# A change to a kernel

A Trainium2 kernel in raw Bass. Each change is traced through the code before it is run; then its result is given, and at the end why.

## The inputs

From the reference program:

~~~python
kernel_name = 'mk_recurrent_d1_jaxref_r4_50f541'
~~~

The reference program's inputs, by name, type and shape:

~~~text
L0_attn_hidden_states: float32 [1, 2048, 1024]
L0_attn_W_in: float32 [4096, 1024]
L0_attn_conv_w: float32 [2048, 4]
L0_attn_conv_b: float32 [2048]
L0_attn_W_x: float32 [96, 2048]
L0_attn_W_dt: float32 [2048, 64]
L0_attn_b_dt: float32 [2048]
L0_attn_A_log: float32 [2048, 16]
L0_attn_D: float32 [2048]
L0_attn_W_out: float32 [1024, 2048]
L0_ffn_gate_q: int32 [2752, 1024]
L0_ffn_gate_scale: float32 [2752]
L0_ffn_gate_A: float32 [1024, 32]
L0_ffn_gate_B: float32 [32, 2752]
L0_ffn_up_q: int32 [2752, 1024]
L0_ffn_up_scale: float32 [2752]
L0_ffn_up_A: float32 [1024, 32]
L0_ffn_up_B: float32 [32, 2752]
L0_ffn_down_q: int32 [1024, 2752]
L0_ffn_down_scale: float32 [1024]
L0_ffn_down_A: float32 [2752, 32]
L0_ffn_down_B: float32 [32, 1024]
~~~

## The kernel

This version passes the check below. Parts that the changes do not touch are left out, as marked.

~~~python
from contextlib import ExitStack
import concourse.bass as bass
from concourse import mybir
F32 = mybir.dt.float32
F16 = mybir.dt.float16
I32 = mybir.dt.int32
ALU = mybir.AluOpType
ACT = mybir.ActivationFunctionType
AX = mybir.AxisListType
P = 128
L, H, DI, N, R, K, I, LR = 2048, 1024, 2048, 16, 64, 4, 2752, 32
T = 512
C = L // T
TT = L // P
TPC = T // P
HK = H // P
# ... lines 17 to 21 left out
S3 = R + 2 * N
# ... lines 23 to 25 left out
LEAD = 1
SEMAPHORES = (
# ... lines 28 to 30 left out
    "s_const s_gsc s_dec s_dub s_inj s_scan s_carry s_turn s_sum s_ev s_acc s_yt s_yev s_gate s_yhi s_parts s_ug0 s_ug1 "
    "s_ys0 s_ys1 s_u15 s_bb0 s_bb1 s_bb2 s_bb3 s_dt0 s_dt1 s_du0 s_du1 s_wq0 s_wq1 s_bt0 s_bt1 s_conv s_g s_u s_scg "
    "s_scu s_lg s_lu s_ex s_sg s_h s_hi s_lo s_hs0 s_hs1 z_in z_sc z_hi z_lo z_mm z_ex z_g z_st0 z_st1 c_in q_cv c_st "
    "d_raw d_up d_al d_bl d_hc0 d_hc1 d_pa d_hah d_hal d_pd d_sc d_lr d_ex d_f d_fs0 d_fs1 w_sc w_hi w_lo "
# ... lines 35 to 40 stand in the diff
EARLY = C
FF0 = GATES - EARLY
UNITS = IT * C
LAST_I = IT - 2
# ... lines 45 to 52 left out
ADDS = TPC - 1
G_SCALE = WS / LR_SCALE
HA_SLOT = (DOWN0 + 4, DOWN0 + 5) + tuple(DOWN0 + 4 * t for t in range(2, TT))
# ... lines 56 to 58 left out
def mixer_kernel(nc, x, win, convw, convb, wx, wdt, bdt, alog, dskip, wout, gu_q, g_scale, u_scale,
# ... lines 60 to 62 left out
    with whole:
# ... lines 64 to 86 left out
        aneg = sb(whole, "aneg", [P, DT, N])
        cT = sb(whole, "cT", [P, TT, N])
# ... lines 89 to 91 left out
        bb = sb(whole, "bb", [P, N // 2, T])
# ... lines 93 to 96 left out
        def region(base, first, shape, dt=F32):
# ... lines 98 to 106 left out
            elif len(shape) == 3:
# ... lines 108 to 118 left out
        ev, _ = region(work, ev_at, (T,))
# ... lines 120 to 133 left out
        z_in, z_sc, z_hi, z_lo, z_mm, z_ex, z_g = (sem("z_" + a) for a in "in sc hi lo mm ex g".split())
        inj = sb(whole, "inj", [P, RING, J, T])
        with ExitStack() as st:
# ... lines 137 to 152 left out
            al, at = region(inj_flat, at, (DT, N))
# ... lines 154 to 156 left out
            btb = btb_all[0:N, :, :]
# ... lines 158 to 184 left out
            groups = ((0, R), (R, N), (R + N, N))
            (f_const, f_nv, f_sd, f_xn, f_tp, f_xh, f_xl, f_sc, f_hi, f_lo, f_z, f_mm, f_cv, f_e, f_u, f_wx,
             f_hl, f_hs, f_sm, f_rv, f_rq, f_rm, f_tt, f_ts, f_tl, f_bt, f_pre, f_mx, f_nab, f_ex, f_ln, f_dt, f_a, f_b, f_ap,
             f_bl, f_bs, f_du, f_ru, f_dv) = (sem("f_" + a) for a in (
                "const nv sd xn tp xh xl sc hi lo z mm cv e u wx hl hs sm rv rq rm tt ts tl bt pre mx nab ex ln dt a b ap "
# ... lines 190 to 196 left out
            def place(u):
                return divmod(u, DT)
            def fresh(w):
                return w // 3 + 1
            def again(u):
                return sum(v % 3 == u % 3 for v in range(DT, u + 1))
# ... lines 203 to 208 left out
            def misc_free(eng, m):
                if m >= 2:
                    c, r = divmod(m - 2, DT + 2)
                    if r == 0:
                        eng.wait_ge(f_tl, LEAD + c + 1)
                    elif r == 1:
# ... lines 215 to 219 left out
            with nc.Block() as block:
                @block.sync
                def _(sp):
# ... lines 223 to 237 left out
                    def store_u(u):
                        c, w = divmod(u, DT)
# ... lines 240 to 278 left out
                    for dst, src in ((ident, ident_in), (wx_sb, wx), (cw, convw), (cb, convb), (bd, bdt), (al, alog),
                                     (dsk, dskip)):
                        sp.dma_start(dst[:], src).then_inc(f_const, 16)
# ... lines 282 to 290 left out
                    for u in range(LAST + 2):
# ... lines 292 to 296 left out
                        elif u + 2 < LAST:
# ... lines 298 to 366 left out
                def _(act):
# ... lines 368 to 378 left out
                    def high(h):
                        i, half = divmod(h, 2)
# ... lines 381 to 389 left out
                    def turn_ts(c):
# ... lines 391 to 397 left out
                        act.activation(btb[:, c % 2, :], misc[1][0:N, :], ACT.Copy).then_inc(f_ts, 1)
# ... lines 399 to 508 left out
                def _(v):
# ... lines 510 to 513 left out
                    def gather(c):
# ... lines 515 to 518 left out
                        v.tensor_scalar(var[:, :, :], mv[:, :, 1:2], 1e-5, None, ALU.add).then_inc(f_nv, 1)
# ... lines 520 to 522 left out
                    def scaled(c, t):
# ... lines 524 to 526 left out
                        v.tensor_scalar(xn[:, i % 2, :], xt[:, t, :], mv[:, t, 0:1], rstd[:, t, :],
                                        ALU.subtract, ALU.mult).then_inc(f_xn, 1)
# ... lines 529 to 534 left out
                    def conv(u):
# ... lines 536 to 538 left out
                        v.tensor_scalar(xc[:, b, :], src[:, :], cw[:, w, K - 1:K], cb[:, w:w + 1],
                                        ALU.mult, ALU.add).then_inc(f_cv, 1)
                        for s in range(1, K):
                            v.wait_ge(f_cv, LEAD + u * 5 + s)
                            v.scalar_tensor_tensor(xc[:, b, s:T], src[:, 0:T - s], cw[:, w, K - 1 - s:K - s],
                                                   xc[:, b, s:T], ALU.mult, ALU.add).then_inc(f_cv, 1)
# ... lines 545 to 548 left out
                        v.tensor_tensor(xc[:, b, 0:K - 1], xc[:, b, 0:K - 1], corr[:, c % 2, w, :], ALU.add).then_inc(f_cv, 1)
                    def silu(u):
# ... lines 551 to 554 left out
                        v.scalar_tensor_tensor(ub[:, u % 3, :], main[u % 3][:, :], 1.0, xc[:, u % 2, :],
                                               ALU.add, ALU.mult).then_inc(f_u, 1)
# ... lines 557 to 560 left out
                    def squares(c):
                        v.wait_ge(f_sm, LEAD + c + 1)
                        v.tensor_tensor(sq[:, :, :], sm[:, :, :], sm[:, :, :], ALU.mult).then_inc(f_rv, 1)
# ... lines 564 to 585 left out
                    def negative(c, w):
# ... lines 587 to 600 left out
                        v.scalar_tensor_tensor(ab[:, k % 2, w % J, :], mx[k % 3][:, w % J, :], -2.0 if c == C - 1 else -2.0 * WS, pre[:, :],
                                               ALU.mult, ALU.add).then_inc(f_nab, 1)
                    def dt_sum(g):
                        k = (C - 1) * G + g
                        v.wait_ge(f_ln, LEAD + k + 1)
                        v.scalar_tensor_tensor(mx[k % 3][:, :, :], mx[k % 3][:, :, :], 1.0 / WS, ab[:, k % 2, :, :],
                                               ALU.mult, ALU.add).then_inc(f_dv, 1)
                    def gate(u):
# ... lines 609 to 612 left out
                        v.scalar_tensor_tensor(gout[:, u % 2, :], ex[:, :], 1.0, bank[(u + 1) % 2][:, :],
                                               ALU.add, ALU.mult).then_inc(z_g, 1)
                    def low_low(r):
                        m, c = divmod(r, C)
                        v.wait_ge(f_xh, LEAD + 2 * TT + r + 1)
                        dst = xa[LR:2 * LR, m, c * T:(c + 1) * T]
# ... lines 619 to 635 left out
                    v.tensor_scalar(cw[:, :, :], cw[:, :, :], 0.5 / WS, None, ALU.mult).then_inc(f_z, 1)
                    v.tensor_scalar(cb[:, :], cb[:, :], 0.5, None, ALU.mult).then_inc(f_z, 1)
                    v.tensor_scalar(bdw[:, :], bd[:, :], WS, None, ALU.mult).then_inc(f_z, 1)
# ... lines 639 to 707 left out
                def _(pool):
# ... lines 709 to 712 left out
                    def head(k):
# ... lines 714 to 724 left out
                        pool.tensor_tensor(taps[:, 0, :, :], taps[:, 0, :, :], taps[:, 1, :, :], ALU.add).then_inc(f_hl, 1)
# ... lines 726 to 739 left out
                    for u in range(LAST + 2):
# ... lines 741 to 747 left out
                        if c == C - 1 and q < 12 and q % 3 == 1:
# ... lines 749 to 754 left out
                            pool.tensor_tensor(reload[1], reload[0], reload[1], ALU.mult).then_inc(f_du, 1)
# ... lines 756 to 768 left out
                def _(pe):
                    def turn_x(h):
# ... lines 771 to 773 left out
                        for k in range(4):
                            mm = pe.transpose(xtp[h % 2][:, k, :], xn[:, i % 2, (4 * half + k) * P:(4 * half + k + 1) * P],
                                              ident[:, :])
                        mm.then_inc(f_tp, 1)
                    def unit(u):
# ... lines 779 to 786 left out
                        for k in range(HK):
                            for part, side in ((0, 0), (0, 1), (1, 0)):
                                mm = pe.matmul(main[u % 3][:, :], ww[:, u % 3, part, k * P:(k + 1) * P], xx[:, c, side, k, :],
                                               start=(k == 0 and part + side == 0), stop=(k == HK - 1 and part == 1))
                        mm.then_inc(f_mm, 1)
                    def w_x(u):
# ... lines 793 to 797 left out
                        for t in range(TPC):
                            mm = pe.matmul(ssm[:, t * S3:(t + 1) * S3], ub[:, u % 3, t * P:(t + 1) * P], wx_sb[:, w, :],
                                           start=False, stop=False, skip_group_check=True)
                        mm.then_inc(f_wx, 1)
                    def turn_sm(c):
                        pe.wait_ge(f_rm, LEAD + 4 * c + 3)
                        misc_free(pe, (DT + 2) * c)
                        for t in range(TPC):
                            mm = pe.transpose(misc[0][:, t * P:(t + 1) * P], tsd[:, t, :], ident[:, :])
                        mm.then_inc(f_tt, 1)
                        misc_free(pe, (DT + 2) * c + 1)
                        for t in range(TPC):
                            mm = pe.transpose(misc[1][0:N, t * P:(t + 1) * P], sm[:, t, R:R + N], ident[:, :])
                        mm.then_inc(f_tt, 1)
# ... lines 812 to 821 left out
                    def low_rank(r, a, b):
# ... lines 823 to 828 left out
                        for k in range(a, b):
                            for side, rows in enumerate((4 * LR, 3 * LR)):
                                mm = pe.matmul((xtp0, xtp1)[r % 2][0:rows, :], a4[:, m * HK + k, 0:rows], xx[:, c, side, k, :],
                                               start=(k == 0 and side == 0), stop=(k == HK - 1 and side == 1),
                                               skip_group_check=True)
                        if b == HK:
                            mm.then_inc(f_tp, 1)
                    def gate_product(u, h):
# ... lines 837 to 840 left out
                        for part, side in ((0, 0), (0, 1), (1, 0)):
                            mm = pe.matmul(bank[(u + 1) % 2][:, :], gw[0][:, part, h * P:(h + 1) * P], xx[:, u, side, h, :],
                                           start=(h == 0 and part + side == 0), stop=(h == HK - 1 and part == 1),
                                           skip_group_check=True)
                        if h == HK - 1:
                            mm.then_inc(z_mm, 1)
# ... lines 847 to 879 left out
        with ExitStack() as st:
            ysum = sb(st, "ysum", [P, 2, TPC, T])
            us = sb(st, "us", [P, 2, T])
            gs = sb(st, "gs", [P, 2, T])
            carry = sb(st, "carry", [P, DT, N])
            gsc = sb(st, "gsc", [P, 2, IT])
            turned = (xtp0, xtp1)
            back = misc0
# ... lines 888 to 919 left out
            (s_const, s_gsc, s_dub, s_scan, s_carry, s_turn, s_sum, s_ev, s_acc, s_yt, s_yev, s_gate, s_yhi, s_parts,
             s_u15, s_conv, s_g, s_u, s_scg, s_scu, s_lg, s_lu, s_ex, s_sg, s_h, s_hi, s_lo) = (sem("s_" + a) for a in (
                "const gsc dub scan carry turn sum ev acc yt yev gate yhi parts u15 conv g u scg scu lg lu ex sg h hi lo"
# ... lines 923 to 925 left out
            (d_raw, d_up, d_al, d_bl, d_pa, d_hah, d_hal, d_pd, d_sc, d_lr, d_ex, d_f) = (
# ... lines 927 to 932 left out
            o_mm, o_r, o_out = (sem("o_" + a) for a in "mm r out".split())
# ... lines 934 to 937 left out
            def unit(k):
                if k < LAST_I * C:
                    return divmod(k, C)
# ... lines 941 to 948 left out
            def down_slot(s):
                return divmod(s - DOWN0, 4) if DOWN0 <= s < DOWN0 + 4 * TT else (None, None)
# ... lines 951 to 965 left out
            def out_done(s):
                if s < OUT0 or s >= SLOTS:
# ... lines 968 to 970 left out
            OUT_EPI = {s: out_done(s - 1) for s in range(SLOTS)}
            def results_before(s):
                return sum(len(OUT_EPI[r]) for r in range(s))
            def backs_until(s):
                return sum(at_back(r, 0)[0] is not None for r in range(s + 1))
            def at_back(slot, lag):
                step, n = divmod(slot - lag, N)
                return (step - 1, BACK_AT.index(n)) if 1 <= step < STEPS and n in BACK_AT else (None, None)
            def atleast(eng, s_, count):
                if count > 0:
                    eng.wait_ge(s_, LEAD + count)
            with nc.Block() as block:
                @block.sync
                def _(sp):
# ... lines 985 to 990 left out
                    def load_gate(half, dst):
                        sp.dma_start(dst, win[DT + half // 2, :, half % 2 * T:(half % 2 + 1) * T]).then_inc(z_in, 16)
                    def load_q(m):
                        if m < 2:
                            sp.wait_ge(q_cv, LEAD + IT)
                        atleast(sp, s_conv, m - 1)
# ... lines 997 to 1003 left out
                    def load_us(step, j):
                        c, g = divmod(step, G)
                        gate = (g * J + j) * C + c
                        sp.wait_ge(z_st[gate % 2], LEAD + gate // 2 * 16 + 16)
                        atleast(sp, s_ys[j % 2], (step * 2 + j // 2) * 16)
# ... lines 1009 to 1014 left out
                    def load_hc(tile):
                        ci, tok = divmod(tile, TPC)
# ... lines 1017 to 1033 left out
                    def load_yc(o):
                        ci, tok = divmod(o, TPC)
# ... lines 1036 to 1038 left out
                        elif o == 1:
# ... lines 1040 to 1063 left out
                    for s in range(SLOTS):
                        step, n = divmod(s, N)
                        if s in WO_AT:
                            w = WO_AT.index(s)
                            i, half = divmod(w, 2)
                            if w == 0:
                                sp.wait_ge(c_st, LEAD + 16 * IT)
                            atleast(sp, w_lo, w)
                            sp.dma_start(wor[:, :], wout[i, :, half * T:(half + 1) * T]).then_inc(c_in, 16)
                        if s % 2 == 1 or s == 0:
                            pair = (s + 9) // 2
                            if pair < STEPS * N // 2:
# ... lines 1076 to 1082 left out
                        if EARLY - 1 <= u < GATES:
                            w, c = divmod(u, C)
                            sp.wait_ge(z_g, LEAD + u + 1)
                            sp.dma_start(gs_s[w // J, c, :, w % J, :], gout[:, u % 2, :]).then_inc(z_st[u % 2], 16)
                        if s - 2 in DQ_AT:
                            i = DQ_AT.index(s - 2)
                            sp.wait_ge(q_cv, LEAD + i + 1)
                            sp.dma_start(dw_s[i], dqh[:, :]).then_inc(c_st, 16)
                        if s in DQ_AT:
                            i = DQ_AT.index(s)
                            atleast(sp, q_cv, i)
# ... lines 1094 to 1128 left out
                        if n == 2 and step + 1 < STEPS:
                            nc_, ng = divmod(step + 1, G)
                            b = (step + 1) % 2
                            atleast(sp, s_inj, N * step)
                            atleast(sp, s_dec, N * J * step)
# ... lines 1134 to 1140 left out
                        y_step, j = at_back(s, 3)
                        if y_step is not None:
                            store_y(y_step, j)
                        if s - 2 in WO_AT:
                            w = WO_AT.index(s - 2)
                            i, half = divmod(w, 2)
# ... lines 1147 to 1152 left out
                        y_step, j = at_back(s, 5)
                        if y_step is not None:
                            y_step, j = (y_step, j + 2) if j < 2 else (y_step + 1, j - 2)
                            if y_step < STEPS - 1:
                                load_us(y_step, j)
                        tile, q = down_slot(s)
                        if tile is not None and q == 0 and 1 <= tile < TT - 1:
# ... lines 1160 to 1166 left out
                        if s == DOWN0 + 4 * TT:
                            sp.wait_ge(d_pd, LEAD + HALVES)
                            sp.wait_ge(c_st, LEAD + 16 * IT + 64 * DT)
                            for a in range(4):
                                for part, dst in enumerate((wo_hi, wo_lo)):
                                    sp.dma_start(dst[:, a * 4:a * 4 + 4, :],
# ... lines 1173 to 1184 left out
                        if s == N * (STEPS - 1) + 3:
                            sp.wait_ge(s_inj, LEAD + N * (STEPS - 1))
                            sp.wait_ge(s_dec, LEAD + N * J * (STEPS - 1))
                            sp.dma_start(dub[:, 0, :, :], u_s[G - 1, C - 1]).then_inc(s_u15, 16)
                            sp.dma_start(dtb[:, 0, :, :], gs_s[G - 1, C - 1]).then_inc(s_u15, 16)
                    sp.wait_ge(s_inj, LEAD + SLOTS)
# ... lines 1191 to 1196 left out
                    stored, loaded = results_before(SLOTS - 2), results_before(SLOTS - 3) + FX
                    for z in range(stored, HALVES):
                        if z >= results_before(SLOTS) and z % 2 and z // 2 + 2 < OUT_TILES:
# ... lines 1200 to 1207 left out
                def _(act):
                    def exp(s, j):
                        if s >= SLOTS:
                            return
                        step, n = divmod(s, N)
                        if n == 0 and j == 0:
                            act.wait_ge(s_dt[step % 2], LEAD + step // 2 * 32 + 32)
                        atleast(act, s_scan, s * J + j - 1)
                        act.activation(decay[j % 2][:, :], dtb[:, step % 2, j, :], ACT.Exp,
                                       scale=aneg[:, step % G * J + j, n:n + 1]).then_inc(s_dec, 1)
                    def convert(m):
                        i, r = divmod(m, C)
# ... lines 1220 to 1223 left out
                        elif i == 1:
# ... lines 1225 to 1229 left out
                    def gate_high(half, src):
                        w, r = divmod(half, 2)
# ... lines 1232 to 1234 left out
                        atleast(act, z_mm, (w - 1) * C)
                        act.activation(gw[w % 2][:, 0, r * T:(r + 1) * T], src, ACT.Copy).then_inc(z_hi, 1)
                    def high(k):
                        act.wait_ge(s_h, LEAD + k + 1)
                        if k < 2:
                            act.wait_ge(z_st[k], LEAD + 16 * GATES // 2)
                        atleast(act, s_hs[k % 2], k // 2 * 16)
# ... lines 1242 to 1253 stand in the diff
                        act.activation(y_part(step, 0, j), gs_of(step, j), ACT.Copy).then_inc(s_yhi, 1)
                    act.wait_ge(s_const, LEAD + 32)
                    for m in range(2):
                        act.activation(gsc[:, m, :], gsc[:, m, :], ACT.Copy, scale=Q_STEP * G_SCALE
                                       ).then_inc(s_gsc, 1)
                    for s in range(SLOTS):
                        step, n = divmod(s, N)
# ... lines 1261 to 1263 left out
                        if EARLY - 1 <= u < GATES:
                            act.wait_ge(z_mm, LEAD + u + 1)
                            atleast(act, z_g, u)
                            act.activation(ex[:, :], bank[u % 3][:, :], ACT.Tanh, scale=0.5 / WS).then_inc(z_ex, 1)
                        if ffn(k):
# ... lines 1269 to 1271 left out
                            atleast(act, s_h, k)
# ... lines 1273 to 1278 left out
                        for y in gate_halves(s):
                            act.wait_ge(d_lr, LEAD + y + 1)
                            atleast(act, d_f, y - 1)
                            act.activation(exd[:, y % 2, :], bank[y % 3][:, :], ACT.Tanh, scale=0.5 / G_SCALE
                                           ).then_inc(d_ex, 1)
                        if s - 1 in WO_AT:
                            w = WO_AT.index(s - 1)
                            act.wait_ge(c_in, LEAD + 16 * IT + 16 * w + 16)
                            act.activation(wor[:, :], wor[:, :], ACT.Copy, scale=WS).then_inc(w_sc, 1)
                            act.wait_ge(w_sc, LEAD + w + 1)
                            act.wait_ge(c_st, LEAD + 16 * IT + 32 * w)
                            act.activation(woh[:, :], wor[:, :], ACT.Copy).then_inc(w_hi, 1)
# ... lines 1291 to 1296 stand in the diff
                            convert(m)
                        if s - 1 in DQ_AT:
                            i = DQ_AT.index(s - 1)
                            act.wait_ge(c_in, LEAD + 16 * i + 16)
                            atleast(act, c_st, 16 * i)
# ... lines 1302 to 1308 left out
                        if s in HA_SLOT:
                            tile = HA_SLOT.index(s)
                            act.wait_ge(d_pa, LEAD + tile + 1)
                            atleast(act, d_lr, 2 * tile)
                            act.activation(ha[0:4 * LR, :], back[0:4 * LR, 0:P], ACT.Copy).then_inc(d_hah, 1)
                        exp(s + 1, 0)
                        if ffn(k + 1):
                            i, p = unit(k + 1)
                            act.wait_ge(s_g, LEAD + k + 2)
# ... lines 1318 to 1325 stand in the diff
                                       inj[:, s % RING, :, T - 1:T], ACT.Copy).then_inc(s_carry, 1)
                        if ffn(k):
                            high(k)
                        for m in end:
                            convert(m)
                        y_step, j = at_back(s, 1)
                        if y_step is not None:
                            y_high(y_step, j)
# ... lines 1334 to 1338 left out
                def _(v):
                    v.memset(carry[:, :, :], 0.0).then_inc(s_carry, 1)
                    v.wait_ge(s_carry, LEAD + 1)
                    def scan(s, j):
                        step, n = divmod(s, N)
# ... lines 1344 to 1346 left out
                        v.tensor_tensor_scan(inj[:, s % RING, j, :], decay[j % 2][:, :], inj[:, s % RING, j, :],
                                             carry[:, step % G * J + j, n:n + 1], ALU.mult, ALU.add
                                             ).then_inc(s_scan, 1)
                    def add_up(s, t):
# ... lines 1351 to 1367 stand in the diff
                            v.wait_ge(s_u15, LEAD + 32)
                        else:
                            v.wait_ge(s_ug[j % 2], LEAD + (step * 2 + j // 2) * 32 + 32)
                        v.wait_ge(s_yt, LEAD + step * J + j + 1)
                        v.scalar_tensor_tensor(us_of(step, j), us_of(step, j),
                                               dsk[:, step % G * J + j:step % G * J + j + 1], back[:, :],
                                               ALU.mult, ALU.add).then_inc(s_yev, 1)
                    def result(z):
                        v.wait_ge(o_mm, LEAD + z + 1)
                        v.wait_ge(o_fx[z % FX], LEAD + z // FX * 32 + 32)
                        v.scalar_tensor_tensor(fo[:, z % FX, :], bank[z % 3][:, :], 0.5 / G_SCALE / WS,
                                               fo[:, z % FX, :], ALU.mult, ALU.mult).then_inc(o_r, 1)
                    for s in range(SLOTS):
# ... lines 1381 to 1384 left out
                        for y in scale_halves(s):
                            v.wait_ge(d_pd, LEAD + y + 1)
                            v.wait_ge(d_up, LEAD + 2)
                            v.tensor_tensor(bank[y % 3][:, :], bank[y % 3][:, :], dscale[:, y % 2, :], ALU.mult
# ... lines 1389 to 1391 left out
                        if EARLY - 1 <= u < GATES:
                            v.wait_ge(z_ex, LEAD + u + 1)
                            atleast(v, z_st[u % 2], u // 2 * 16)
                            v.scalar_tensor_tensor(gout[:, u % 2, :], ex[:, :], 1.0, bank[u % 3][:, :],
                                                   ALU.add, ALU.mult).then_inc(z_g, 1)
                        if ffn(k):
                            v.wait_ge(s_ex, LEAD + k + 1)
                            v.scalar_tensor_tensor(ex[:, :], ex[:, :], 1.0, bank[(2 * k + 1) % 3][:, :], ALU.add, ALU.mult
# ... lines 1400 to 1402 left out
                        for y in gate_halves(s):
                            v.wait_ge(d_ex, LEAD + y + 1)
                            atleast(v, d_fs[y % 2], y // 2 * 16)
                            v.scalar_tensor_tensor(fb[:, y % 2, :], exd[:, y % 2, :], 1.0, bank[y % 3][:, :],
                                                   ALU.add, ALU.mult).then_inc(d_f, 1)
# ... lines 1408 to 1410 left out
                        if s in HA_SLOT:
                            v.wait_ge(d_hah, LEAD + HA_SLOT.index(s) + 1)
                            v.tensor_tensor(ha[LR:2 * LR, :], back[LR:2 * LR, 0:P], ha[LR:2 * LR, :], ALU.subtract
                                            ).then_inc(d_hal, 1)
                        if s:
                            add_up(s - 1, 2)
                        if ffn(k):
                            v.wait_ge(s_lu, LEAD + k + 1)
                            v.wait_ge(s_sg, LEAD + k + 1)
                            atleast(v, s_lo, k)
                            v.scalar_tensor_tensor(hb[:, :], ex[:, :], 0.5 / (G_SCALE * G_SCALE),
                                                   bank[(2 * k + 2) % 3][:, :], ALU.mult, ALU.mult).then_inc(s_h, 1)
                        if s == DOWN0 + 3:
                            v.wait_ge(d_up, LEAD + 1)
                            v.scalar_tensor_tensor(db[2 * LR:3 * LR, :], dbr[2 * LR:3 * LR, :], WS,
                                                   db[2 * LR:3 * LR, :], ALU.mult, ALU.subtract).then_inc(d_bl, 1)
                        scan(s, 3)
# ... lines 1428 to 1434 stand in the diff
                        result(z)
                    last = STEPS - 1
                    for j in range(J):
                        d_u(last, j)
                        v.wait_ge(s_yev, LEAD + last * J + j + 1)
                        v.tensor_tensor(gs_of(last, j), us_of(last, j), gs_of(last, j), ALU.mult).then_inc(e_gate, 1)
# ... lines 1441 to 1450 left out
                def _(pool):
                    def gate_low(half, src):
                        w, r = divmod(half, 2)
# ... lines 1454 to 1456 left out
                    for e in range(SLOTS + 6):
                        half, odd = divmod(e + EARLY, 2)
                        if odd == 0 and EARLY <= half < 2 * DT:
                            gate_low(half, gr[:, :])
                        if e - 4 in WO_AT:
# ... lines 1462 to 1467 stand in the diff
                            atleast(pool, s_turn, (e - RING + 1) * TPC)
                            atleast(pool, s_carry, e - RING + 2 if e >= RING else 1)
                            if n == 0 and step < G:
                                pool.wait_ge(s_du[step % 2], LEAD + step // 2 * 32 + 32)
# ... lines 1472 to 1475 left out
                            pool.tensor_tensor(inj[:, e % RING, :, :], dub[:, step % 2, :, :],
                                               bb[:, e % 8:e % 8 + 1, :].broadcast_to([P, J, T]), ALU.mult
                                               ).then_inc(s_inj, 1)
                            if 8 <= n < 8 + J and G <= step + 1 < STEPS:
                                b, j = (step + 1) % 2, n - 8
                                pool.wait_ge(s_du[b], LEAD + (step + 1) // 2 * 32 + 32)
# ... lines 1482 to 1492 stand in the diff
                            pool.tensor_tensor(hh[:, k % 2, 1, :], hb[:, :], hh[:, k % 2, 0, :], ALU.subtract
                                               ).then_inc(s_lo, 1)
                        for z in OUT_EPI.get(e - 4, ()):
                            pool.wait_ge(o_r, LEAD + z + 1)
                            pool.tensor_tensor(xo[:, z % FX, :], xo[:, z % FX, :], fo[:, z % FX, :], ALU.add
                                               ).then_inc(o_out, 1)
                        y_step, j = at_back(e, 3)
                        if y_step is not None:
                            pool.wait_ge(s_yev, LEAD + y_step * J + j + 1)
                            pool.tensor_tensor(gs_of(y_step, j), us_of(y_step, j), gs_of(y_step, j), ALU.mult
                                               ).then_inc(s_gate, 1)
                        y_step, j = at_back(e, 4)
                        if y_step is not None:
                            pool.wait_ge(s_yhi, LEAD + y_step * J + j + 1)
                            pool.tensor_tensor(y_part(y_step, 1, j), gs_of(y_step, j), y_part(y_step, 0, j),
                                               ALU.subtract).then_inc(s_parts, 1)
                    for z in range(results_before(SLOTS), HALVES):
                        pool.wait_ge(o_r, LEAD + z + 1)
                        pool.tensor_tensor(xo[:, z % FX, :], xo[:, z % FX, :], fo[:, z % FX, :], ALU.add
# ... lines 1512 to 1528 stand in the diff
                        if j == 0:
                            pe.wait_ge(s_sum, LEAD + (step + 1) * N * ADDS + (step == STEPS - 1))
                            if step < STEPS - 1:
                                pe.wait_ge(s_acc, LEAD + (step + 1) * (N - 1))
                        atleast(pe, s_yev, step * J + j)
                        for t in range(TPC):
                            mm = pe.transpose(dst[:, t * P:(t + 1) * P], ysum[:, step % 2, t, j * P:(j + 1) * P],
                                              ident[:, :])
                        mm.then_inc(s_yt, 1)
                    def gate_product(u, a, b):
                        w, c = divmod(u, C)
                        if a == 0:
                            atleast(pe, z_g, u - 2)
                        for h in range(a, b):
                            if c == 0 and h % 4 == 0:
                                pe.wait_ge(z_lo, LEAD + 2 * w + h // 4 + 1)
                            for part, side in ((0, 0), (0, 1), (1, 0)):
                                mm = pe.matmul(bank[u % 3][:, :], gw[w % 2][:, part, h * P:(h + 1) * P],
                                               xx[:, c, side, h, :], start=(h == 0 and part + side == 0),
                                               stop=(h == HK - 1 and part == 1), skip_group_check=True)
                        if b == HK:
                            mm.then_inc(z_mm, 1)
                    def product(k, half, a, b):
                        i, p = unit(k)
                        dst = bank[(2 * k + half + 1) % 3]
                        if a == 0:
                            if 2 * k + half < 3:
                                pe.wait_ge(z_g, LEAD + GATES - 2 + 2 * k + half)
                            if half == 0:
                                pe.wait_ge(s_conv, LEAD + i * C + C)
                                atleast(pe, s_h, k - 1)
                            else:
                                atleast(pe, s_sg, k)
                        for h in range(a, b):
                            w = w16[:, i % 2, (half * HK + h) * P:(half * HK + h + 1) * P]
                            pe.matmul(dst[:, :], w, xx[:, p, 0, h, :], start=(h == 0), stop=False,
                                      skip_group_check=True)
                            mm = pe.matmul(dst[:, :], w, xx[:, p, 1, h, :], start=False, stop=False,
                                           skip_group_check=True)
                        if b == HK:
                            mm.then_inc((s_g, s_u)[half], 1)
# ... lines 1570 to 1576 left out
                    def down(tile, a, b):
                        for m in range(a, b):
                            half, r = divmod(m, 2 * IT - 1)
                            i, part = divmod(r, 2)
                            y = 2 * tile + half
                            if r == 0:
# ... lines 1583 to 1586 left out
                                atleast(pe, d_f, y - 2)
                            if y == 0 and part == 0 and i in (0, 8, 16):
                                pe.wait_ge(x_ld[i // 8], LEAD + (DW_PARTS[i // 8][1] - DW_PARTS[i // 8][0]) * 8)
                            mm = pe.matmul(bank[y % 3][:, :], hc[tile % 2][:, i, part, :],
                                           dw[:, i, half * T:(half + 1) * T], start=(r == 0), stop=False,
                                           skip_group_check=True)
                            if r == 2 * IT - 2:
                                mm.then_inc(d_pd, 1)
                    def down_low(tile, s):
# ... lines 1596 to 1598 left out
                        atleast(pe, d_hal, tile)
                        pe.wait_ge(s_yev, LEAD + backs_until(s))
                        for i in range(IT):
                            for part, rows in enumerate((4 * LR, 3 * LR)[:2 if i < IT - 1 else 1]):
                                mm = pe.matmul(back[0:rows, 0:P], da[:, i, 0:rows], hc[tile % 2][:, i, part, :],
                                               start=(i == 0 and part == 0), stop=(i == IT - 1), skip_group_check=True)
                        mm.then_inc(d_pa, 1)
                    def down_rank(y):
                        tile, half = divmod(y, 2)
                        pe.wait_ge(d_sc, LEAD + y + 1)
                        pe.wait_ge(d_hal, LEAD + tile + 1)
# ... lines 1610 to 1613 left out
                    def out_product(a, b):
                        for m in range(a, b):
                            z, i, w = out_member(m)
                            o, half = divmod(z, 2)
# ... lines 1618 to 1630 left out
                            elif i < 3 * J:
# ... lines 1632 to 1634 left out
                            mm = pe.matmul(bank[z % 3][:, :], y, (wo_hi, wo_hi, wo_lo)[w][:, i, half * T:(half + 1) * T],
                                           start=(i == 0 and w == 0), stop=(i == DT - 1 and w == 2),
                                           skip_group_check=True)
                            if i == DT - 1 and w == 2:
                                mm.then_inc(o_mm, 1)
                    for s in range(SLOTS):
# ... lines 1641 to 1643 left out
                        if tile is not None:
# ... lines 1645 to 1648 left out
                        def piece(u):
                            if s < FF0:
                                gate_product(s + EARLY, 2 * u, 2 * u + 2)
                            if tile is not None:
# ... lines 1653 to 1655 left out
                        if s:
                            turn(s - 1, 0)
# ... lines 1658 to 1660 left out
                        if s:
                            turn(s - 1, 1)
                        if ffn(k):
                            product(k, 0, 2, 5)
# ... lines 1665 to 1679 stand in the diff
                        for y in scale_halves(s):
                            if y % 2 == 0 or y == 1:
                                down_rank(y)
                        if s:
                            turn(s - 1, 3)
# ... lines 1685 to 1688 left out
                        if s + 1 in HA_SLOT:
                            down_low(HA_SLOT.index(s + 1), s)
                    for t in range(TPC):
                        turn(SLOTS - 1, t)
                    first = 24 * (SLOTS - OUT0)
                    for j in range(J):
                        out_product(first + 12 * j, first + 12 * j + 12)
                        y_back(STEPS - 1, j, back)
# ... lines 1697 to 1702 left out
def kernel(L0_attn_hidden_states, L0_attn_W_in, L0_attn_conv_w, L0_attn_conv_b, L0_attn_W_x, L0_attn_W_dt,
# ... lines 1704 to 1722 left out
    ins = dict(
# ... lines 1724 to 1731 left out
        alog=np.asarray(L0_attn_A_log).reshape(DT, P, N).transpose(1, 0, 2),
# ... lines 1733 to 1752 left out
    for name, shape, dt in (("u_s", (G, C, P, J, T), F32), ("gs_s", (G, C, P, J, T), F32),
                            ("dt_s", (G, C, P, J, T), F32), ("du_s", (G, P, J, T), F32),
                            ("w_s", (DT, P, 2, HK * P), F16), ("da_s", (P, IT * 4 * LR), F16),
                            ("bt_s", (N, L), F32), ("h_s", (UNITS, P, 2, T), F16),
# ... lines 1757 to 1762 left out
~~~

## The check

Each version is built for the chip and then run in the instruction-level simulator with its race detector on. The run must end, and the outputs must be finite and agree with the reference within bounds. A version can fail by a data race, a semaphore race, a deadlock, NaN or inf, wrong values, a read of memory that it has not written, or a refusal by the build. The simulator fills memory that was never written with NaN and refuses most reads of bytes that still belong to an earlier tile.

## Change 1, to the kernel above

~~~diff
--- before.py
+++ after.py
@@ -35,6 +35,7 @@
     "x_ld0 x_ld1 x_ld2 x_ld3 o_y0 o_y1 o_mm o_fx0 o_fx1 o_fx2 o_fx3 o_r o_out o_st0 o_st1 o_st2 o_st3 e_y e_gate e_lo "
 ).split()
 RING = 4
+ORDER = (0, 3, 1, 2)
 STEPS = C * G
 SLOTS = STEPS * N
 GATES = DT * C
@@ -1242,12 +1243,12 @@
                         act.activation(hh[:, k % 2, 0, :], hb[:, :], ACT.Copy).then_inc(s_hi, 1)
                     def weigh(s):
                         step, n = divmod(s, N)
-                        act.wait_ge(s_turn, LEAD + s * TPC + TPC)
+                        act.wait_ge(s_turn, LEAD + s * TPC + ORDER.index(ADDS) + 1)
                         if n == 0:
                             atleast(act, s_yt, (step - 1) * J)
                         else:
                             atleast(act, s_acc, step * (N - 1) + n - 1)
-                        act.activation(ysum[:, step % 2, ADDS, :] if n == 0 else ev[:, :], turned[ADDS % 2][:, :],
+                        act.activation(ysum[:, step % 2, ADDS, :] if n == 0 else ev[:, :], turned[ORDER.index(ADDS) % 2][:, :],
                                        ACT.Copy, scale=cT[:, step // G * TPC + ADDS, n:n + 1]).then_inc(s_ev, 1)
                     def y_high(step, j):
                         act.wait_ge(s_gate, LEAD + step * J + j + 1)
@@ -1291,6 +1292,8 @@
                         half = (s + EARLY + 3) // 2
                         if s % 2 == 1 and half < 2 * DT:
                             gate_high(half, gr[:, :])
+                        if s:
+                            weigh(s - 1)
                         exp(s, 3)
                         middle, end = pieces(s)
                         for m in middle:
@@ -1318,8 +1321,6 @@
                             act.wait_ge(s_gsc, LEAD + 1)
                             act.activation(bank[(2 * k + 3) % 3][:, :], bank[(2 * k + 3) % 3][:, :], ACT.Copy,
                                            scale=gsc[:, 0, i:i + 1]).then_inc(s_scg, 1)
-                        if s:
-                            weigh(s - 1)
                         exp(s + 1, 1)
                         act.wait_ge(s_scan, LEAD + s * J + J)
                         act.activation(carry[:, step % G * J:step % G * J + J, n:n + 1],
@@ -1351,17 +1352,18 @@
                         step, n = divmod(s, N)
                         dst = ysum[:, step % 2, t, :]
                         weight = cT[:, step // G * TPC + t, n:n + 1]
-                        v.wait_ge(s_turn, LEAD + s * TPC + t + 1)
+                        q = ORDER.index(t)
+                        v.wait_ge(s_turn, LEAD + s * TPC + q + 1)
                         if n == 0:
                             if t == 0:
                                 atleast(v, s_yt, (step - 1) * J)
-                            v.tensor_scalar(dst, turned[t % 2][:, :], weight, None, ALU.mult).then_inc(s_sum, 1)
+                            v.tensor_scalar(dst, turned[q % 2][:, :], weight, None, ALU.mult).then_inc(s_sum, 1)
                         else:
                             if t < ADDS:
                                 v.wait_ge(s_sum, LEAD + (s - 1) * ADDS + t + 1)
                             else:
                                 v.wait_ge(s_acc, LEAD + step * (N - 1) + n - 1)
-                            v.scalar_tensor_tensor(dst, turned[t % 2][:, :], weight, dst, ALU.mult, ALU.add
+                            v.scalar_tensor_tensor(dst, turned[q % 2][:, :], weight, dst, ALU.mult, ALU.add
                                                    ).then_inc(s_sum, 1)
                     def d_u(step, j):
                         if step == STEPS - 1:
@@ -1428,7 +1430,7 @@
                         step, j = at_back(s, 0)
                         if step is not None:
                             d_u(step, j)
-                    for t in range(TPC):
+                    for t in ORDER:
                         add_up(SLOTS - 1, t)
                     shown = len(out_done(SLOTS - 1)) + results_before(SLOTS)
                     for z in range(results_before(SLOTS), shown):
@@ -1462,6 +1464,11 @@
                             w = WO_AT.index(e - 4)
                             pool.wait_ge(w_hi, LEAD + w + 1)
                             pool.tensor_tensor(wol[:, :], wor[:, :], woh[:, :], ALU.subtract).then_inc(w_lo, 1)
+                        step, n = divmod(e - 4, N)
+                        if 0 <= e - 4 < SLOTS - 1 and n:
+                            pool.wait_ge(s_ev, LEAD + e - 4 + 1)
+                            pool.tensor_tensor(ysum[:, step % 2, ADDS, :], ysum[:, step % 2, ADDS, :], ev[:, :],
+                                               ALU.add).then_inc(s_acc, 1)
                         if (0 < e < SLOTS):
                             step, n = divmod(e, N)
                             pair = e // 2
@@ -1482,11 +1489,6 @@
                                 pool.wait_ge(s_dt[b], LEAD + (step + 1) // 2 * 32 + 32)
                                 pool.tensor_tensor(dub[:, b, j, :], dub[:, b, j, :], dtb[:, b, j, :], ALU.mult
                                                    ).then_inc(s_dub, 1)
-                        step, n = divmod(e - 4, N)
-                        if 0 <= e - 4 < SLOTS - 1 and n:
-                            pool.wait_ge(s_ev, LEAD + e - 4 + 1)
-                            pool.tensor_tensor(ysum[:, step % 2, ADDS, :], ysum[:, step % 2, ADDS, :], ev[:, :],
-                                               ALU.add).then_inc(s_acc, 1)
                         k = e - 4 - FF0
                         if ffn(k):
                             pool.wait_ge(s_hi, LEAD + k + 1)
@@ -1512,17 +1514,21 @@
                                            ).then_inc(o_out, 1)
                 @block.tensor
                 def _(pe):
-                    def turn(s, t):
-                        if t == 0:
+                    def turn(s, q):
+                        t = ORDER[q]
+                        if q == 0:
                             pe.wait_ge(s_scan, LEAD + s * J + J)
-                        if t == 1:
-                            atleast(pe, s_ev, s)
-                        elif t:
-                            pe.wait_ge(s_sum, LEAD + s * ADDS + t - 1)
-                        else:
+                            atleast(pe, s_sum, s * ADDS - 1)
+                        if q == 1:
                             atleast(pe, s_sum, s * ADDS)
+                        if q == 2:
+                            pe.wait_ge(s_sum, LEAD + s * ADDS + 1)
+                        if q == 3 and s < SLOTS - 1:
+                            pe.wait_ge(s_ev, LEAD + s + 1)
+                        if q == 3 and s == SLOTS - 1:
+                            pe.wait_ge(s_sum, LEAD + s * ADDS + 2)
                         for j in range(J):
-                            mm = pe.transpose(turned[t % 2][:, j * P:(j + 1) * P],
+                            mm = pe.transpose(turned[q % 2][:, j * P:(j + 1) * P],
                                               inj[:, s % RING, j, t * P:(t + 1) * P], ident[:, :])
                         mm.then_inc(s_turn, 1)
                     def y_back(step, j, dst):
@@ -1665,15 +1671,15 @@
                         if ffn(k - 1):
                             low_rank(k - 1, 1)
                         piece(1)
-                        y_step, j = at_back(s, 0)
-                        if y_step is not None:
-                            atleast(pe, d_hal, sum(h <= s for h in HA_SLOT))
-                            y_back(y_step, j, back)
                         for y in scale_halves(s):
                             if y % 2 == 1 and y > 1:
                                 down_rank(y)
                         if s:
                             turn(s - 1, 2)
+                        y_step, j = at_back(s, 0)
+                        if y_step is not None:
+                            atleast(pe, d_hal, sum(h <= s for h in HA_SLOT))
+                            y_back(y_step, j, back)
                         if ffn(k):
                             product(k, 0, 5, 8)
                         piece(2)
~~~

### Trace

1. Hunks in order.
- `ORDER = (0, 3, 1, 2)` is a new module tuple. Its inverse is t0 at q0, t3 at q1, t1 at q2, t2 at q3.
- `weigh`: the s_turn threshold becomes s*4+2, and the source becomes `turned[1]`.
- ACT loop: `weigh(s - 1)` moves from after the s_scg block to before `exp(s, 3)`.
- `add_up`: the s_turn threshold and `turned` index use q; `ysum` and `cT` still use t.
- V tail: adds run in order 0, 3, 1, 2.
- Pool: the s_acc add for slot e-4 moves before the injection of slot e.
- PE `turn(s, q)`: new waits on s_sum and s_ev; bank q%2, data tile t.
- PE loop: `y_back` moves behind the odd `down_rank` calls and `turn(s-1, 2)`.

2. Constants: TPC=4, ADDS=3, J=4, N=16, C=4, DT=16. `STEPS = C * G` with G=4 gives 16, so SLOTS is 256. LEAD is left off the counts below.

3. Do readers and writer agree on bank and data? q0 puts tile 0 in xtp0, q1 puts tile 3 in xtp1, q2 puts tile 1 in xtp0, q3 puts tile 2 in xtp1. `add_up(s,0)` waits 4s+1 and reads `turned[0]`; `add_up(s,1)` waits 4s+3 and reads `turned[0]`; `add_up(s,2)` waits 4s+4 and reads `turned[1]`. `weigh` waits 4s+2 and reads `turned[1]`, with weight `TPC + ADDS`, tile 3. All four match, so the values stay right.

4. Can a transpose overwrite a bank still being read? In slots before the last, s_sum rises by three: t0, t1, t2.
- q0 of slot s overwrites xtp0, last read by `add_up(s-1,1)`, count 3(s-1)+2 = 3s-1. The line is `atleast(pe, s_sum, s * ADDS - 1)`.
- q1 overwrites xtp1, last read by `add_up(s-1,2)`, count 3s. The line waits 3s.
- q2 overwrites xtp0, read by `add_up(s,0)`, count 3s+1. The line waits 3s+1.
- q3 overwrites xtp1, read by `weigh(s)`, s_ev count s+1. The line waits s+1.
At s=0, q0 and q1 have counts -1 and 0, so `atleast` emits nothing; q2 waits 1 and q3 waits s_ev 1. At s=100 the counts are 299, 300, 301 and s_ev 101. These waits cover same-bank reads by both engines, which the Trainium skill's PSUM page treats as collisions per bank and quadrant.

5. Last slot, s=255. V does t0 (766), t3 (767), t1 (768), t2 (769). q1 waits 765. q2 waits 766. q3 waits 255*3+2 = 767, exactly the t3 read of xtp1. V reads `ysum[..., 3]` after s_acc 15*15+14 = 239. Pool gives 15 adds for each of steps 0 to 14 and 14 in step 15, also 239. `add_up(255,1)` waits s_sum 254*3+2 = 764 and t2 waits 765, both met. The final `y_back` waits 16*16*3+1 = 769. The tail balances.

6. Pool move. Does acc(e-4) before injection e close a circle? acc(e-4) needs `weigh(e-4)`, in ACT iteration e-3. That weigh needs acc(e-5) from Pool iteration e-1 and q1 of slot e-4 from PE iteration e-3. Neither needs injection e, which feeds scan e. From the ACT side, `weigh(s-1)` at iteration s needs acc(s-2) in Pool iteration s+2. Injection s+1 wants s_turn 4(s-2) and s_carry s-1, both from iterations at or before s-1. `gate_low` at e=s+2 takes half (s+6)/2, made by `gate_high` in ACT iteration s-1, and w_hi likewise. No circle. `step, n` is reassigned inside `if (0 < e < SLOTS)` before use, so the injection indices are intact.

7. Is `ev` or `ysum[3]` raced? `weigh(s)` with n>0 waits for all earlier acc adds, and Pool waits s_ev s+1, so each alternates. For n=0 ACT writes `ysum[step%2]` after s_yt (step-1)*4, which covers the `y_back` calls of step-2. Acc(n=1) follows s_ev of its own slot, hence also that write. The moved block takes its wait with it.

8. ACT move. `weigh(s-1)` now precedes `exp(s,3)`, so scan(s,3) depends on PE q1. That q1 waits s_sum 3(s-1), all adds of slot s-2. V issues the last of those in iteration s-1, ahead of scan(s-1,3). The s_g wait on ACT now lies after the weigh, which only loosens it. The printed ACT waits ahead of it are z_mm, d_lr and w-side waits; z_mm for s belongs to the product finished in PE iteration s-1.

9. V now waits later transposes. `add_up(s-1,2)` needs q3, at the end of PE iteration s, behind y_back, even down_rank, product(k,0,5,8) and piece(2).
- `y_back` wants d_hal counting HA slots up to s. V's HA block is before `add_up(s-1, 2)`. Its d_hah comes from ACT after `exp(s,3)`, which needs scans 0 and 1 and the weigh.
- `down_rank(1)` also wants d_hal of tile 0, again before that add.
- piece(2) with c==0 wants z_lo of half 2w+1, from the top of Pool iteration s+2, free by step 6.
- product half 0 wants s_h k-1, made in an earlier iteration.

10. `add_up(s-1,1)` needs q2. Its V position is left out, perhaps before HA. If so, anything on PE before q2 that needs V's HA of slot s would hang. `y_back` was such a call; it now follows q2. The odd `down_rank` with y>1 waits d_hal of its own tile: tile 1 has HA at DOWN0+5 while y=3's product ends with slots DOWN0+4 to +7, and tile t>=2 has HA at DOWN0+4t, before its products finish. y==1 is excluded and sits after q2. piece(1) needs d_f or z_g of halves three back. low_rank(k-1,1) has its waits in left-out lines; the scaling it needs appears tied to ACT work ahead of the weigh, but that is not shown.

11. Does y_back still get complete sums? At j=0 it waits all adds of the previous step, the last made by V in iteration step*N. BACK_AT is left out. If it held 0, the old order would also have waited on a transpose issued later, so its first entry is at least 1. Then the sum comes from iteration s-1 or earlier, and acc of slot step*N-1 from Pool iteration at most s+2, reachable by step 6. `down_low` still follows y_back and waits `backs_until(s)`; V's `d_u` of slot s comes after q3, which PE issues before `down_low`.

12. Injection into `inj[e % RING]` waits s_turn 4(e-3), meaning all four q of slot e-4, independent of order. The ring reuse holds. New operands are SBUF on Pool and PSUM reads on ACT and V only, as the skill's PSUM rules demand.

13. Weighing up: bank reuse, counts, tail and data mapping all agree. The riskiest new access is the q3 transpose into xtp1 over the tile ACT weighs, closed by `pe.wait_ge(s_ev, LEAD + s + 1)` and by 767 in the last slot. The residual risk is a circle through left-out waits on PE ahead of q2. The forecast is a pass.

Verdict before the run: it passes the check (chance of passing: 87 in 100).

### Result

The version passed the check. It also gave the right result on a Trainium2 chip.

## Why change 1 passed

A near version deadlocked:

~~~text
DeadlockException: Deadlock detected!
simulate(): machine quiescent with 9 timeline(s) still parked — deadlock:
  Core 0: PE waits for DVE, DVE waits for PE.
  Core 0: PE is stuck at I-30087 (EventSemaphore, just before kernel.py:1541): d_hal (Sem223) is 2 and must be >= 3. DVE I-16945 (TensorTensor, kernel.py:1415) would add 1, but comes 5 instructions after I-16936, where DVE is stuck; 14 more instructions would add to it.
  Core 0: DVE is stuck at I-16936 (EventSemaphore, just before kernel.py:1366): s_turn (Sem163) is 619 and must be >= 620. PE I-30096 (Matmult, kernel.py:1531) would add 1, but comes 8 instructions after I-30087, where PE is stuck; 405 more instructions would add to it.
[cut]
~~~

From that version to this one:

~~~diff
--- before.py
+++ after.py
@@ -1672,8 +1672,4 @@
                             low_rank(k - 1, 1)
                         piece(1)
-                        y_step, j = at_back(s, 0)
-                        if y_step is not None:
-                            atleast(pe, d_hal, sum(h <= s for h in HA_SLOT))
-                            y_back(y_step, j, back)
                         for y in scale_halves(s):
                             if y % 2 == 1 and y > 1:
@@ -1681,4 +1677,8 @@
                         if s:
                             turn(s - 1, 2)
+                        y_step, j = at_back(s, 0)
+                        if y_step is not None:
+                            atleast(pe, d_hal, sum(h <= s for h in HA_SLOT))
+                            y_back(y_step, j, back)
                         if ffn(k):
                             product(k, 0, 5, 8)
~~~

The easiest place to break is PE's order around `y_back`. Under `ORDER = (0, 3, 1, 2)` tile 1 is transposed at q=2. `add_up(s - 1, 1)` therefore needs `turn(s - 1, 2)`, where the old kernel needed the second transpose, issued above `y_back`.

The near version kept `atleast(pe, d_hal, sum(h <= s for h in HA_SLOT))` above `turn(s - 1, 2)`. Its message shows the resulting circle. DVE waits for s_turn 620 and it is 619. With LEAD = 1, 620 is 1 + 154*4 + 3, so the wait is tile 1 of slot 154, made in iteration 155. PE waits for d_hal 3, a count of two HA slots. The `ha[LR:2 * LR, :]` subtraction that would add it comes 5 instructions behind DVE's stuck wait. The transpose DVE needs comes 8 instructions behind PE's.

Here `turn(s - 1, 2)` stands before that d_hal wait, so tile 1's add can run, then the HA subtraction, then `y_back`. q=3 may stay behind `y_back`, because `add_up(s - 1, 2)` is printed after the HA block.

Bank reuse is kept by the `turn` waits: s_sum 3s-1, 3s and 3s+1, then s_ev s+1, or s_sum 767 in the last slot. The deciding rule, that each engine's queue meets its waits in order, comes from the code and the message.

The trace in hindsight. The forecast was right. Step 10 decided it: a `y_back` ahead of q2 would hang if tile 1's add precedes HA. The trace could only say "perhaps before HA", since those V lines are left out; the near run's message confirms that position.

Step 10 is false in "piece(1) needs d_f or z_g of halves three back". `gate_product` waits on z_g only when a == 0, and piece(1) calls it with a = 2; for h 2 and 3 it has no wait at all. Step 8's list of the printed ACT waits ahead of the weigh is also incomplete: `atleast(act, z_g, u)`, `atleast(act, s_h, k)` and `atleast(act, d_f, y - 1)` are printed there too.

Step 10 on `low_rank` and step 8 on the z_mm index rested on left-out lines, and step 11 inferred BACK_AT. The pass settles the doubt about circles through hidden PE waits, for this schedule in the simulator; the chip run also gave the right result.

To carry over. When the order of transposes in a shared ring is permuted, find for each consumer which issue position it now waits on, and check that no wait placed ahead of that position on the producer needs work queued behind the consumer.
